# Filler matmuls on the tensor engine during idle stretches late in attention and before the expert phase

A Trainium2 kernel in raw Bass, reviewed for correctness before it was run.

## The reference

~~~python
import numpy as np
import jax
import jax.numpy as jnp
def _softmax(x, axis=-1):
    return jax.nn.softmax(x, axis=axis)
def _gelu(x):
    return jax.nn.gelu(x, approximate=True)
def _silu(x):
    return jax.nn.silu(x)
def _sigmoid(x):
    return jax.nn.sigmoid(x)
def _layernorm(x, axis=-1, eps=1e-05):
    m = jnp.mean(x, axis=axis, keepdims=True)
    v = jnp.var(x, axis=axis, keepdims=True)
    return (x - m) / jnp.sqrt(v + eps)
def _scatter_add(tgt, idx, src, axis=0):
    return tgt.at[idx].add(src)
def _segment_sum(src, seg, n):
    return jax.ops.segment_sum(src, seg, n)
kernel_name = 'mk_adaln_d1_jaxref_r8_998096'
def setup_inputs(seed: int=0):
    np.random.seed(seed)
    _w = jnp.asarray
    def _L0_attn_setup():
        import jax, jax.numpy as jnp
        import numpy as np
        D_MODEL = 128
        NUM_HEADS = 16
        D_K = D_MODEL // NUM_HEADS
        ROPE_THETA = 10000.0
        def _apply_rope(t):
            S, dk = (t.shape[-2], t.shape[-1])
            inv_freq = 1.0 / ROPE_THETA ** (jnp.arange(0, dk, 2) / dk)
            angles = jnp.outer(jnp.arange(S), inv_freq)
            cos = jnp.repeat(jnp.cos(angles), 2, axis=-1).astype(t.dtype)
            sin = jnp.repeat(jnp.sin(angles), 2, axis=-1).astype(t.dtype)
            t_even = t[..., 0::2]
            t_odd = t[..., 1::2]
            t_rot = jnp.stack([-t_odd, t_even], axis=-1).reshape(t.shape)
            return t * cos + t_rot * sin
        key = jax.random.key(seed)
        kx, kq, kk, kv, ko = jax.random.split(key, 5)
        B, S = (4, 256)
        std = (2.0 / (D_MODEL + D_MODEL)) ** 0.5
        def w(k):
            return jax.random.truncated_normal(k, -3.0, 3.0, (D_MODEL, D_MODEL), jnp.float32) * std
        return {'x': jax.random.normal(kx, (B, S, D_MODEL), jnp.float32), 'Wq': w(kq), 'Wk': w(kk), 'Wv': w(kv), 'Wo': w(ko)}
    _L0_attn_in = _L0_attn_setup()
    def _L0_ffn_setup():
        import jax, jax.numpy as jnp
        import numpy as np
        import math
        N_EXP = 8
        TOP_K = 2
        CAPACITY_FACTOR = 1.25
        def _capacity(num_tokens):
            cap = math.floor(TOP_K * CAPACITY_FACTOR * num_tokens / N_EXP)
            cap += cap % 2
            return int(cap)
        key = jax.random.key(seed)
        k1, k2, k3, k4 = jax.random.split(key, 4)
        B, C, d = (4, 128, 128)
        x = jax.random.normal(k1, (B, C, d), dtype=jnp.float32)
        w_g = jax.random.normal(k2, (d, N_EXP), dtype=jnp.float32) * 0.02
        c_fc = jax.random.normal(k3, (N_EXP, d, 4 * d), dtype=jnp.float32) * 0.02
        c_proj = jax.random.normal(k4, (N_EXP, 4 * d, d), dtype=jnp.float32) * 0.02
        return {'x': x, 'w_g': w_g, 'c_fc': c_fc, 'c_proj': c_proj}
    _L0_ffn_in = _L0_ffn_setup()
    _L0_c = _w((lambda *s: np.random.randn(*s).astype(np.float32) * 0.05)(1, 128))
    _L0_wmod = _w((lambda *s: np.random.randn(*s).astype(np.float32) * 0.05)(128, 6 * 128) * 128 ** (-0.5))
    _d = {'L0_attn_x': _L0_attn_in['x'], 'L0_attn_Wq': _L0_attn_in['Wq'], 'L0_attn_Wk': _L0_attn_in['Wk'], 'L0_attn_Wv': _L0_attn_in['Wv'], 'L0_attn_Wo': _L0_attn_in['Wo'], 'L0_ffn_w_g': _L0_ffn_in['w_g'], 'L0_ffn_c_fc': _L0_ffn_in['c_fc'], 'L0_ffn_c_proj': _L0_ffn_in['c_proj'], 'L0_c': _L0_c, 'L0_wmod': _L0_wmod}
    _x0 = _d['L0_attn_x']
    _d['L0_attn_x'] = jax.random.normal(jax.random.fold_in(jax.random.key(seed), 1), (1, 2048, 128), dtype=_x0.dtype)
    del _x0
    return _d
def reference(L0_attn_x, L0_attn_Wq, L0_attn_Wk, L0_attn_Wv, L0_attn_Wo, L0_ffn_w_g, L0_ffn_c_fc, L0_ffn_c_proj, L0_c, L0_wmod):
    def _L0_attn_ref(x, Wq, Wk, Wv, Wo):
        import jax, jax.numpy as jnp
        import numpy as np
        D_MODEL = 128
        NUM_HEADS = 16
        D_K = D_MODEL // NUM_HEADS
        ROPE_THETA = 10000.0
        def _apply_rope(t):
            S, dk = (t.shape[-2], t.shape[-1])
            inv_freq = 1.0 / ROPE_THETA ** (jnp.arange(0, dk, 2) / dk)
            angles = jnp.outer(jnp.arange(S), inv_freq)
            cos = jnp.repeat(jnp.cos(angles), 2, axis=-1).astype(t.dtype)
            sin = jnp.repeat(jnp.sin(angles), 2, axis=-1).astype(t.dtype)
            t_even = t[..., 0::2]
            t_odd = t[..., 1::2]
            t_rot = jnp.stack([-t_odd, t_even], axis=-1).reshape(t.shape)
            return t * cos + t_rot * sin
        B, S, D = x.shape
        H, dk = (NUM_HEADS, D_K)
        q = jnp.einsum('bsi,io->bso', x, Wq).reshape(B, S, H, dk).swapaxes(1, 2)
        k = jnp.einsum('bsi,io->bso', x, Wk).reshape(B, S, H, dk).swapaxes(1, 2)
        v = jnp.einsum('bsi,io->bso', x, Wv).reshape(B, S, H, dk).swapaxes(1, 2)
        q = _apply_rope(q)
        k = _apply_rope(k)
        scores = jnp.einsum('bhqd,bhkd->bhqk', q, k) / dk ** 0.5
        causal = jnp.tril(jnp.ones((S, S), dtype=bool))
        scores = jnp.where(causal, scores, -jnp.inf)
        attn = jax.nn.softmax(scores, axis=-1)
        out = jnp.einsum('bhqk,bhkd->bhqd', attn, v)
        out = out.swapaxes(1, 2).reshape(B, S, D)
        return jnp.einsum('bsi,io->bso', out, Wo)
    def _L0_ffn_ref(x, w_g, c_fc, c_proj):
        import jax, jax.numpy as jnp
        import numpy as np
        import math
        N_EXP = 8
        TOP_K = 2
        CAPACITY_FACTOR = 1.25
        def _capacity(num_tokens):
            cap = math.floor(TOP_K * CAPACITY_FACTOR * num_tokens / N_EXP)
            cap += cap % 2
            return int(cap)
        B, C, d = x.shape
        T = B * C
        cap = _capacity(T)
        xt = x.reshape(T, d)
        logits = xt @ w_g
        top_v, top_i = jax.lax.top_k(logits, TOP_K)
        full = jnp.full_like(logits, -jnp.inf)
        full = full.at[jnp.arange(T)[:, None], top_i].set(top_v)
        probs = jax.nn.softmax(full, axis=-1)
        exp_mask = jax.nn.one_hot(top_i, N_EXP, dtype=jnp.int32)
        exp_mask = jnp.transpose(exp_mask, (1, 0, 2))
        exp_rank = jnp.cumsum(exp_mask.reshape(TOP_K * T, N_EXP), axis=0) - 1
        exp_rank = exp_rank.reshape(TOP_K, T, N_EXP)
        exp_mask = exp_mask * (exp_rank < cap).astype(jnp.int32)
        exp_rank = jnp.sum(exp_mask * exp_rank, axis=-1)
        exp_weights = exp_mask.astype(x.dtype) * probs[None]
        rank_oh = jax.nn.one_hot(exp_rank, cap, dtype=x.dtype)
        cb_weight = jnp.einsum('kte,ktc->tec', exp_weights, rank_oh)
        sec_mask = (cb_weight != 0).astype(x.dtype)
        exp_batches = jnp.einsum('tec,td->ecd', sec_mask, xt)
        h = jax.nn.gelu(jnp.einsum('ecd,edf->ecf', exp_batches, c_fc), approximate=False)
        exp_out = jnp.einsum('ecf,efd->ecd', h, c_proj)
        out = cb_weight.reshape(T, N_EXP * cap) @ exp_out.reshape(N_EXP * cap, d)
        return out.reshape(B, C, d)
    x = L0_attn_x
    mod = (_silu(L0_c) @ L0_wmod).reshape(L0_c.shape[0], 6, 1, -1)
    sa, ca, ga, sb, cb, gb = (mod[:, 0], mod[:, 1], mod[:, 2], mod[:, 3], mod[:, 4], mod[:, 5])
    ga = (2 * (ga >= 0) - 1) * jnp.maximum(jnp.abs(ga), 0.25)
    gb = (2 * (gb >= 0) - 1) * jnp.maximum(jnp.abs(gb), 0.25)
    h = _layernorm(x, axis=-1) * (1 + ca) + sa
    x = x + ga * _L0_attn_ref(h, L0_attn_Wq, L0_attn_Wk, L0_attn_Wv, L0_attn_Wo)
    h = _layernorm(x, axis=-1) * (1 + cb) + sb
    x = x + gb * _L0_ffn_ref(h, L0_ffn_w_g, L0_ffn_c_fc, L0_ffn_c_proj)
    return x
_drawn_inputs = setup_inputs
def setup_inputs(seed=0):
    import zlib
    import numpy as np
    out = dict(_drawn_inputs(seed))
    spreads = {}
    factors = {'L0_attn_Wq': 2.929,
     'L0_attn_Wk': 2.835,
     'L0_ffn_w_g': 6.83,
     'L0_ffn_c_fc': 6.067,
     'L0_ffn_c_proj': 5.962}
    for name, (base, spread) in spreads.items():
        noise = np.random.default_rng([zlib.crc32(name.encode()), seed]).standard_normal(out[name].shape)
        drawn = base * np.exp(spread * noise) if base else spread * noise
        out[name] = jnp.asarray(drawn.astype(out[name].dtype))
    for name, factor in factors.items():
        out[name] = (out[name] * factor).astype(out[name].dtype)
    return out
~~~

## The kernel before

This version passed the check below.

Parts that the change does not touch are left out, as marked.

~~~python
import numpy as np
import concourse.bass as bass
from concourse import mybir
from contextlib import ExitStack
P = 128
S = 2048
D = 128
H = 16
DK = D // H
NT = S // P
QB = 512
NB = S // QB
TB = QB // P
GH = 4
NG = H // GH
NPAIR = H // 2
E = 8
TOPK = 2
F = 4 * D
NF = F // P
CAP = 2 * int(1.25 * S) // E
CT = CAP // P
NSLOT = E * CAP
ROW = D + 2
NOWHERE = 1e6
SCALE = float(DK) ** -0.5
EPS = 1e-5
TERMS = [(0, 1), (0, 2), (0, 0), (1, 0), (2, 0), (1, 1)]
ROWS = DK * len(TERMS)
KROWS = ROWS + 3
DW = 2
AW = 3
PR = 16
D_KIND = ("mod", "q", "k", "max", "norm", "wo", "logit", "rank")
A_KIND = ("xt", "v", "negmax", "ot", "h2t", "score")
QW = 256
NC = S // QW
UT = QW // P
NU = NC * NG
MB = 4
# ... lines 41 to 61 left out
BATCHES = [(TB * b, TB) for b in range(NB - 1)] + [(TB * (NB - 1), UT), (TB * (NB - 1) + UT, UT)]
BATCH_AFTER = {2 * b + 1: b for b in range(NB - 1)} | {NC - 2: NB - 1, NC - 1: NB}
ROUTES = [(0, TB * (NB - 1))] + BATCHES[NB - 1:]
LN_TILES = [slice(0, TB), slice(TB, 2 * TB), slice(2 * TB, NT)]
MAXR = ROUTES[0][1]
# ... lines 67 to 76 left out
LAUNCH_AT = {2: 4, 3: 12}
class Planner:
    ROW, COL, FULL = "row", "col", "full"
    SWITCH, DRAIN, SEEN = 0.1, 0.165, 0.095
    EXTRA = {"xt": (0.44, 0.65), "q": (1.72, 1.2), "k": (1.72, 1.2), "v": (0.86, 0.5), "norm": (0.88, 1.0),
             "ot": (0.44, 0.5), "wo": (0.86, 2.7), "h2t": (0.44, 0.65), "logit": (1.0, 5.0), "rank": (0.6, 6.0),
             "negmax": (0.12, 0.3)}
    def __init__(self):
        self.plan = [("ln", 0), ("xt", 0), ("mod", 0), ("ln", 1), ("xn", 1), ("ln", 2), ("q", 0), ("k", 0), ("xt", 1)]
        self.plan += [("rest", 0, n) for n in range(4)] + [("q", 1), ("k", 1), ("mod", 1)]
        self.plan += [("rest", 1, n) for n in range(4)] + [("v", 0), ("v", 1)]
        self.pe = self.dve = self.act = self.pool = 0.0
        self.mode = self.ROW
        self.d_free, self.a_free = [0.0] * DW, [0.0] * AW
        self.nd = self.na = 0
        self.exp_end, self.av_end, self.evac_end = [], [], {-1: 0.0}
# ... lines 93 to 95 left out
        self.unit = -1
    def switch(self, mode):
        return self.SWITCH if mode != self.mode else 0.0
    def issue(self, mode, at, busy):
        self.mode = mode
        self.pe = at + busy
        return self.pe + self.DRAIN + self.SEEN
    def d_start(self, mode, ready=0.0):
        return max(self.pe + self.switch(mode), self.d_free[self.nd % DW], ready)
    def a_start(self, banks, mode, ready=0.0):
        return max([self.pe + self.switch(mode), ready] + [self.a_free[(self.na + n) % AW] for n in range(banks)])
    def d_use(self, seen, pace, last):
        start = max(self.dve, seen)
        self.dve = start + pace
        self.d_free[self.nd % DW] = start + last + 0.06
        self.nd += 1
    def a_use(self, seen, pace, last):
# ... lines 113 to 117 left out
    def piece(self, u, n, at):
        pairs, i, k0, keys = max_pieces(u)[n]
        masked = k0 + keys == P * (i + 1)
        columns = len(pairs) * keys
        seen = self.issue(self.ROW, at, columns / 2400 + 0.004 * len(pairs) + 0.112 * masked * len(pairs))
        self.d_use(seen, 0.064 + columns / 480, 0.155 + columns / 480)
        self.plan.append(("max", u, n))
        if n == len(max_pieces(u)) - 1:
            self.plan.append(("maxend", u))
            self.dve += 0.3
            self.pool = max(self.pool, self.dve + 0.1) + 1.5
            self.chains.append([self.pool + 0.1, [("negmax", u)]])
    def scores(self, u, kt, a, at):
        wide = score_columns(u, kt)
        seen = self.issue(self.ROW, at, wide / 2400 + 0.008 + 0.224 * on_diagonal(u, kt))
        for half in range(2):
            self.exp_end.append(self.a_use(seen, 0.05 + wide / 1200, 0.17 + wide / 1200) + 0.06)
        self.plan.append(("score", u, kt, a))
    def av_time(self, part):
        u, kt, n = part
        _, lo, hi = key_columns(u, kt)[n]
        return (hi - lo) / 600 - 0.02
    def avs(self, part, at):
        u, kt, n = part
        seen = self.issue(self.COL, at, self.av_time(part))
        self.plan.append(("av",) + part)
        if n == 0:
            return
        self.av_end.append(seen)
        c, g = units()[u]
        if kt == c:
            self.plan.append(("evac", u))
            self.act = max(self.act, seen) + 0.27
            self.evac_end[u] = self.act + 0.18
            if g == NG - 1 and c in BATCH_AFTER:
                self.chains.append([self.act + 0.2, epilogue(BATCH_AFTER[c])])
    def chain_start(self, chain):
        step = chain[1][0]
        if step[0] == "logit" and any(s[0] == "scatter" and s[1] < step[1] for c in self.chains for s in c[1]):
            return float("inf")
        if step[0] in D_KIND:
            return self.d_start(self.FULL, chain[0])
        if step[0] in A_KIND:
            return self.a_start(1, self.FULL, chain[0])
        return max(self.pe, chain[0])
    def chain_step(self, chain, at):
        step = chain[1].pop(0)
        kind = step[0]
        self.plan.append(step)
        end = at
        if kind in D_KIND:
            busy, use = self.EXTRA[kind]
            self.d_use(self.issue(self.FULL, at, busy), use, use)
            end = self.dve + (2.0 if kind == "wo" else 0.1)
        elif kind in A_KIND:
            busy, use = self.EXTRA[kind]
            end = self.a_use(self.issue(self.FULL, at, busy), use, use + 0.1) + 0.1
            if kind == "negmax":
                self.score_ready[step[1]] = end + (FLIGHT_EARLY if step[1] < EARLY else FLIGHT)
# ... lines 177 to 185 left out
            self.rows_in[step[1]] = end + 14.0
        chain[0] = end
        if not chain[1]:
            self.chains.remove(chain)
    def run(self):
        pieces = [(u, n) for u in range(NU) for n in range(len(max_pieces(u)))]
        scores = [(u, kp, a) for u in range(NU) for kp in range(units()[u][0] + 1) for a in range(GH // 2)]
        groups = [(u, kp, n) for u in range(NU) for kp in range(units()[u][0] + 1) for n in range(2)]
        while pieces or scores:
            if pieces and pieces[0][0] > self.unit:
                self.unit = pieces[0][0]
                self.chains += [[self.pe, projections(b)] for b, first in LAUNCH_AT.items() if first == self.unit]
            never = float("inf")
            at_max = self.d_start(self.ROW) if pieces else never
            if pieces and pieces[0][1] == 0 and pieces[0][0] % (2 * NG) == 0 and pieces[0][0] >= 4 * NG:
                at_max = max(at_max, self.rows_in.get(pieces[0][0] // (2 * NG), never))
            at_score = never
            if scores:
                u, kt, a = scores[0]
                t = len(self.exp_end)
                if u in self.score_ready and (t < PR or len(self.av_end) > (t - PR + 1) // GH):
                    at_score = self.a_start(2, self.ROW, self.score_ready[u])
                    if t >= PR:
                        at_score = max(at_score, self.av_end[(t - PR + 1) // GH] - 0.4)
            chain = min(self.chains, key=lambda c: (self.chain_start(c), c[0])) if self.chains else None
            at_chain = self.chain_start(chain) if chain else never
            at_av, end_av = never, never
            done = len(self.av_end)
            if groups and len(self.exp_end) >= GH * (done + 1):
                at_av = max(self.pe + self.switch(self.COL), self.exp_end[GH * (done + 1) - 1])
                if groups[0][1:] == (0, 0):
                    at_av = max(at_av, self.evac_end[groups[0][0] - 1])
                end_av = at_av + self.av_time(groups[0]) + self.SWITCH
            soon = min(at_max, at_score, at_chain, at_av)
            if soon == never:
                raise ValueError("nothing can go on")
            near = soon + NEAR
            if at_chain <= near and at_chain - chain[0] > AGE:
                self.chain_step(chain, at_chain)
            elif self.mode == self.COL and at_av <= near and groups[0][2] and end_av <= min(at_score, at_max) + JOIN:
                self.avs(groups.pop(0), at_av)
            elif at_score <= near and self.act - at_score < CALM:
                self.scores(*scores.pop(0), at_score)
            elif at_score <= near and pieces and scores and pieces[0][0] - scores[0][0] > AHEAD:
                self.scores(*scores.pop(0), at_score)
            elif at_max <= near and (self.dve - at_max < CALM or at_score > near):
                self.piece(*pieces.pop(0), at_max)
            elif at_score <= near:
                self.scores(*scores.pop(0), at_score)
            elif at_chain <= near and (at_chain + 0.5 < min(at_score, at_max) + LATE or at_chain + 0.5 < min(at_score, at_max) or chain[1][0][0] == "negmax"):
                self.chain_step(chain, at_chain)
            elif at_av <= near and (end_av <= at_score + LATE and end_av <= at_max + LATE_D or min(at_score, at_max) == never):
                self.avs(groups.pop(0), at_av)
            elif min(at_max, at_score, at_chain) < never and min(at_max, at_score, at_chain) <= soon + HOLD:
                if at_score <= min(at_max, at_chain):
                    self.scores(*scores.pop(0), at_score)
                elif at_max <= at_chain:
                    self.piece(*pieces.pop(0), at_max)
                else:
                    self.chain_step(chain, at_chain)
            elif at_av < never:
                self.avs(groups.pop(0), at_av)
            elif at_chain < never:
                self.chain_step(chain, at_chain)
            elif at_score <= at_max:
                self.scores(*scores.pop(0), at_score)
            else:
                self.piece(*pieces.pop(0), at_max)
        for part in groups:
            self.avs(part, self.pe)
        while self.chains:
            chain = min(self.chains, key=self.chain_start)
            self.chain_step(chain, self.chain_start(chain))
        return self.plan
NEAR, CALM, LATE, LATE_D, HOLD, JOIN = 0.05, 1.0, 0.3, -0.2, 0.2, -1.0
FLIGHT, AGE = 4.2, 3.0
AHEAD = 4
FLIGHT_EARLY, EARLY = 6.0, 16
LOADS_FROM, GATES_FROM, ZEROS_FROM = 16, 23, 8
GET_AFTER = (1, 2)
class Steps:
    def __init__(self):
        self.plan = Planner().run()
        self.dring = {s: n for n, s in enumerate(x for x in self.plan if x[0] in D_KIND)}
        self.aring, self.areads, self.tile = {}, {}, {}
        self.bank_use = []
        for s in self.plan:
            if s[0] not in A_KIND:
                continue
            self.aring[s] = len(self.bank_use)
            if s[0] != "score":
                self.areads[s] = len(self.areads) + 1
                self.bank_use.append(("read", self.areads[s]))
                continue
            _, u, kp, a = s
            for half in range(2):
                self.tile[u, kp, 2 * a + half] = len(self.tile)
                self.bank_use.append(("exp", len(self.tile)))
def block_kernel(nc, x, Wq, Wk, Wv, Wo, w_g, c_fc, c_proj, c, wmod, cos_t, sin_t, pad_t, out):
    f32, bf16, u32 = mybir.dt.float32, mybir.dt.bfloat16, mybir.dt.uint32
    ALU, ACT, AX = mybir.AluOpType, mybir.ActivationFunctionType, mybir.AxisListType
    st = Steps()
    plan, dring, aring = st.plan, st.dring, st.aring
    q_rows = nc.dram_tensor("q_rows", (H, ROWS, S), bf16)
    k_rows = nc.dram_tensor("k_rows", (H, ROWS, S), bf16)
    slots_x = nc.dram_tensor("slots_x", (NSLOT, ROW), f32)
    parts_y = nc.dram_tensor("parts_y", (TOPK * S, D), f32)
    ctx = ExitStack()
    with ctx:
        def sb(name, shape, dt=f32):
            return ctx.enter_context(nc.sbuf_tensor(name, shape, dt))
        def sem(name):
            return ctx.enter_context(nc.semaphore(name))
        X = sb("X", [P, NT, D])
        XN = sb("XN", [P, NT, ROW])
        hT = sb("hT", [P, S])
        KS = sb("KS", [P, NPAIR, S], bf16)
        QP = sb("QP", [P, NPAIR, 2, QB], bf16)
        VX = sb("VX", [P, NT, H, DK + 1])
        PRB = sb("PRB", [P, PR, QB])
        part_set = sb("part_set", [P, 2, 2, 3, QB], bf16)
        CS = sb("CS", [P, 2, S])
        W1 = CS[:, :, :].rearrange("p a s -> p (a s)").rearrange("p (e f) -> p e f", e=E)
        W2 = sb("W2", [P, E, NF, D])
        OT = sb("OT", [P, NG, QB])
        RT = sb("RT", [P, 2, 3, QB])
# ... lines 312 to 314 left out
        MODB = sb("MODB", [P, 2, D])
# ... lines 316 to 318 left out
        sign = sb("sign", [P, D])
        stats = sb("stats", [P, NT, 6])
        mv = sb("mv", [P, 2, NT, 2])
        veps = sb("veps", [P, NT])
        half = sb("half", [P, NT])
        rstd = sb("rstd", [P, 2, NT])
        shift = sb("shift", [P, 2, NT])
        ident = sb("ident", [P, P])
        mask_i = sb("mask_i", [P, 2, P], bf16)
# ... lines 328 to 337 left out
        LG = sb("LG", [P, MAXR, E])
# ... lines 339 to 349 left out
        back_to = sb("back_to", [P, E, CT], u32)
        row_id = sb("row_id", [P, TOPK, NT])
        row_u = sb("row_u", [P, TOPK, NT], u32)
        wt = sb("wt", [P, 3, MAXR])
        empty = sb("empty", [P, CT, ROW])[:, :, :]
        XK = sb("XK", [P, MAXR, ROW])
        On = sb("On", [P, TB, D])
        XK_late = RT[:, 0, :, :].rearrange("p r q -> p (r q)")[:, 0:(NT - MAXR) * ROW].rearrange("p (t d) -> p t d", d=ROW)
        OnT = sb("OnT", [P, QB])
        flat = KS[:, :, :].rearrange("p a s -> p (a s)").bitcast(f32)
        XB = flat[:, 0:2 * CT * ROW].rearrange("p (n t d) -> p n t d", n=2, t=CT)
        XBT = flat[:, 3 * CAP:5 * CAP].rearrange("p (n s) -> p n s", n=2)
        YB = flat[:, 5 * CAP:7 * CAP].rearrange("p (n t d) -> p n t d", n=2, t=CT)
        flatq = QP[:, :, :, :].rearrange("p h a s -> p (h a s)").bitcast(f32)
        flatp = PRB[:, :, :].rearrange("p a b -> p (a b)")
        HG = [half[:, 0:NF * CAP].rearrange("p (f s) -> p f s", f=NF) for half in (flatq, flatp[:, TOPK * NT * D:])]
        GY = flatp[:, 0:TOPK * NT * D].rearrange("p (k t d) -> p k t d", k=TOPK, t=NT)
        WK = ctx.enter_context(nc.psum_tensor("work", [P, 2 * DW, QB], f32))
        SC = [ctx.enter_context(nc.psum_tensor(f"score{i}", [P, QB], f32)) for i in range(3)]
        AV = ctx.enter_context(nc.psum_tensor("av", [P, QB], f32))
# ... lines 370 to 389 left out
        modt_ok, modb_ok = sem("modt_ok"), sem("modb_ok")
        d_full, d_free = [sem(f"d_full{i}") for i in range(DW)], [sem(f"d_free{i}") for i in range(DW)]
        a_full, a_read = [sem(f"a_full{i}") for i in range(AW)], sem("a_read")
        roped, parts_ok = sem("roped"), sem("parts_ok")
# ... lines 394 to 398 left out
        diff_ok, ediff_ok, oh_ok, rows_ok = (sem(n) for n in ("diff_ok", "ediff_ok", "oh_ok", "rows_ok"))
        scattered, xk_ok = sem("scattered"), sem("xk_ok")
        xb_in = [sem(f"xb_in{i}") for i in range(2)]
        xbt_ps, xbt_ok = sem("xbt_ps"), sem("xbt_ok")
# ... lines 403 to 409 left out
        def wait_full(eng, step):
            if step[0] in D_KIND:
                r = dring[step]
                eng.wait_ge(d_full[r % DW], 2 * (r // DW + 1))
                return WK[:, 2 * (r % DW):2 * (r % DW) + 2, :]
            r = aring[step]
            eng.wait_ge(a_full[r % AW], r // AW + 1)
            return SC[r % AW]
        def wait_read(eng, step):
            if step[0] in D_KIND:
                eng.wait_ge(d_free[dring[step] % DW], dring[step] // DW + 1)
            else:
                eng.wait_ge(a_read, st.areads[step])
# ... lines 423 to 425 left out
        def slot_free(step):
            return d_free[dring[step] % DW]
        def xk_tiles(first, nt):
            if first < MAXR:
# ... lines 430 to 441 left out
        PUTS = 16 * 6
# ... lines 443 to 451 left out
        def _(sp):
# ... lines 453 to 512 left out
            def reload_q(b, t):
                sp.wait_ge(exped, t + 1)
                sp.wait_ge(qk_put[b], PUTS)
                for par in range(2):
                    sp.dma_start(QP[64 * par:64 * par + ROWS, :, b % 2, :],
                                 q_pairs[par, :, :, QB * b:QB * (b + 1)]).then_inc(qk_got[b], 16)
            def load_w2(n):
                two = slice(2 * n, 2 * n + 2)
# ... lines 521 to 527 left out
            def fill_parts(n):
                rows = slice(n * CT * P, min((n + 1) * CT, TOPK * NT) * P)
                dst = parts_y[rows, :].rearrange("(t p) d -> p t d", p=P)
                sp.dma_start(dst, empty[:, 0:min(CT, TOPK * NT - n * CT), 0:D]).then_inc(parts_zero, 16)
            loads = [(load_w2, n) for n in range(E // 2)]
            loads += [(load_w1, n) for n in range(E // 2)] + [(fill_parts, n) for n in range(TOPK * NT // CT + 1)]
# ... lines 534 to 560 left out
            assert went >= len(loads)
            sp.wait_ge(scattered, 16 * TOPK * NT)
            for e in range(E):
                if e >= 2:
# ... lines 565 to 581 left out
        def _(pool):
# ... lines 583 to 630 left out
            for s in plan:
# ... lines 632 to 702 left out
                elif s[0] == "scatter":
# ... lines 704 to 708 left out
                    if b >= 1 and m == 0:
                        pool.wait_ge(scattered, 16 * (TOPK * first))
                    k, t = 1 - m // nt, m % nt
                    row = XN[:, first + t, :] if k == 0 else xk_tiles(first + t, 1)[:, 0, :]
                    g.indirect_dma_start(out=slots_x[:, :],
                                         out_offset=bass.IndirectOffsetOnAxis(
                                             ap=put_at[:, b % 2, k * nt + t:k * nt + t + 1], axis=0),
                                         in_=row, in_offset=None, bounds_check=NSLOT - 1,
                                         oob_is_err=False).then_inc(scattered, 16)
            pool.wait_ge(parts_zero, 16 * (TOPK * NT // CT + 1))
            for e in range(E):
                if e < E - 1:
# ... lines 721 to 823 left out
        def _(dve):
# ... lines 825 to 830 left out
            for s in plan:
# ... lines 832 to 968 left out
                elif kind == "rank":
# ... lines 970 to 1018 left out
                    if b >= 2:
                        dve.wait_ge(scattered, 16 * TOPK * ROUTES[b - 1][0])
                    v.tensor_copy(put_at[:, b % 2, 0:TOPK * nt], slot_s[:, 2, 0:TOPK * nt]).then_inc(dve_step, 1)
                    n[0] += 1
# ... lines 1023 to 1028 left out
            for e in range(E + 1):
                if e < E:
                    dve.wait_ge(xbt_ps, e + 1)
                    if e >= 2:
                        for i in range(2):
                            dve.wait_ge(up_full[i], (e - 1) * NF // 2)
                    v.tensor_scalar(XBT[:, e % 2, 0:QB], SC[0][:, :], modT[:, 3:4], modT[:, 2:3],
                                    ALU.mult, ALU.add).then_inc(xbt_ok, 1)
                    v.tensor_scalar(XBT[:, e % 2, QB:CAP], SC[1][:, 0:CAP - QB], modT[:, 3:4], modT[:, 2:3],
                                    ALU.mult, ALU.add).then_inc(xbt_ok, 1)
                    dve.wait_ge(xb_in[e % 2], 16 * (e // 2 + 1))
# ... lines 1040 to 1042 left out
                    dve.wait_ge(yb_out[(E - 1) % 2], 16 * CT * ((E - 1) // 2))
                    for t in range(CT):
                        dve.wait_ge(last_ps, t + 1)
                        v.tensor_tensor(YB[:, (E - 1) % 2, t, :], last_bank(t),
                                        XB[:, (E - 1) % 2, t, D + 1:D + 2].to_broadcast([P, D]),
                                        ALU.mult).then_inc(last_ok, 1)
                elif e >= 1:
                    f = e - 1
                    dve.wait_ge(down_ps, f + 1)
                    if f >= 2:
                        dve.wait_ge(yb_out[f % 2], 16 * CT * (f // 2))
                    v.tensor_tensor(YB[:, f % 2, 0:4, :], AV[:, :].rearrange("p (t d) -> p t d", t=4),
                                    XB[:, f % 2, 0:4, D + 1:D + 2].to_broadcast([P, 4, D]), ALU.mult).then_inc(dve_step, 1)
                    v.tensor_tensor(YB[:, f % 2, 4, :], SC[2][:, 0:D],
                                    XB[:, f % 2, 4, D + 1:D + 2].to_broadcast([P, D]), ALU.mult).then_inc(dve_step, 1)
                    n[0] += 2
                    dve.wait_ge(dve_step, n[0])
                    dve.sem_inc(yb_ok, 1)
            for b in range(NB):
                tiles = slice(TB * b, TB * (b + 1))
                dve.wait_ge(parts_in[b], 16 * TOPK)
                chain(v.tensor_tensor(X[:, tiles, :], X[:, tiles, :], GY[:, 0, tiles, :], ALU.add))
                v.tensor_tensor(X[:, tiles, :], X[:, tiles, :], GY[:, 1, tiles, :], ALU.add).then_inc(out_ok, 1)
        @block.tensor
        def _(pe):
            t_ = nc.tensor
            def take(step):
                r = dring[step]
                if r >= DW:
                    pe.wait_ge(d_free[r % DW], r // DW)
                return WK[:, 2 * (r % DW):2 * (r % DW) + 2, :], d_full[r % DW]
            def take_bank(step, n=0):
                r = aring[step] + n
                if r >= AW:
                    wait_bank(pe, r - AW)
                return SC[r % AW], a_full[r % AW]
            pe.wait_ge(const_ok, 1)
            for s in plan:
                kind = s[0]
                if kind == "mod":
                    w, ok = take(s)
                    w = w[:, 0, :]
                    pe.wait_ge(silu_ok, 1)
                    pe.wait_ge(wm_in, 16)
                    if s[1] == 0:
                        for n, i in enumerate((0, 1, 3, 4)):
                            last = t_.matmul(w[:, n:n + 1], wm[:, i * D:(i + 1) * D], silu_b[:, 0:1],
                                             start=True, stop=True)
                    else:
                        for n, i in enumerate((2, 5)):
                            last = t_.matmul(w[:, n * D:(n + 1) * D], silu_b[:, :], wm[:, i * D:(i + 1) * D],
                                             start=True, stop=True)
                    last.then_inc(ok, 2)
                elif kind == "xt":
                    b = s[1]
                    w, ok = take_bank(s)
                    pe.wait_ge(xn_ok, TB * (b + 1))
                    for t in range(TB):
                        last = t_.transpose(w[:, t * P:(t + 1) * P], XN[:, TB * b + t, 0:D], ident[:, :])
                    last.then_inc(ok, 1)
                elif kind in ("q", "k"):
                    b = s[1]
                    w, ok = take(s)
                    wait_read(pe, ("xt", b))
                    pe.wait_ge(rot_ok, 4)
                    for n in range(2):
                        t_.matmul(w[:, n, :], wsb[:, 4 * n + (kind == "k"), :], hT[:, QB * b:QB * (b + 1)],
                                  start=True, stop=True).then_inc(ok, 1)
                elif kind == "v":
                    b = s[1]
                    w, ok = take_bank(s)
                    wait_read(pe, ("xt", b))
                    pe.wait_ge(w_in, 16 * 2)
                    for t in range(TB):
                        last = t_.matmul(w[:, t * P:(t + 1) * P], hT[:, (TB * b + t) * P:(TB * b + t + 1) * P],
                                         wsb[:, 2, :], start=True, stop=True)
                    last.then_inc(ok, 1)
                elif kind == "max":
# ... lines 1121 to 1132 left out
                    for n, a in enumerate(pairs):
                        done = n == len(pairs) - 1
                        for half in range(2):
                            rows = slice(64 * half, 64 * half + ROWS)
                            last = t_.matmul(w[:, half, n * keys:(n + 1) * keys],
                                             QP[rows, 2 * g + a, b % 2, (i % TB) * P:(i % TB + 1) * P],
                                             KS[rows, 2 * g + a, k0:k0 + keys], start=True, stop=not ends)
                            if done and not ends:
                                last.then_inc(ok, 1)
                        for part in range(2 if ends else 0):
                            for half in range(2):
                                rows = slice(64 * half, 64 * half + 64)
                                last = t_.matmul(w[:, half, (n + 1) * keys - P:(n + 1) * keys], mask_i[rows, part, :],
                                                 mask_c[rows, part, :], start=False, stop=part == 1)
                                if done and part == 1:
                                    last.then_inc(ok, 1)
                elif kind == "negmax":
# ... lines 1150 to 1152 left out
                    for i in range(UT):
                        last = t_.transpose(w[0:3 * GH, 0:QW // 2].bitcast(bf16)[:, i * P:(i + 1) * P],
                                            nmp[:, u % MB, i].rearrange("p n r a -> p (n r a)"), identb)
                    last.then_inc(ok, 1)
                elif kind == "score":
# ... lines 1158 to 1164 left out
                    for n, (at, lo, hi) in enumerate(key_columns(u, kp)):
                        kt, q0 = 2 * kp + n, QW * (c % 2)
                        for half, (w, ok) in enumerate(banks):
                            rows = slice(64 * half, 64 * half + KROWS)
                            last = t_.matmul(w[:, at:at + hi - lo], KS[rows, 2 * g + a, kt * P:(kt + 1) * P],
                                             QP[rows, 2 * g + a, c // 2 % 2, q0 + lo:q0 + hi], start=True,
                                             stop=not on_diagonal(u, kp))
                            if n == 1 and not on_diagonal(u, kp):
                                last.then_inc(ok, 1)
                        for part in range(2 if on_diagonal(u, kp) else 0):
                            for half, (w, ok) in enumerate(banks):
                                rows = slice(64 * half, 64 * half + 64)
                                last = t_.matmul(w[:, at:at + P], mask_c[rows, part, :], mask_i[rows, part, :],
                                                 start=False, stop=part == 1)
                                if n == 1 and part == 1:
                                    last.then_inc(ok, 1)
                elif kind == "av":
# ... lines 1182 to 1192 left out
                    for j in range(GH):
                        last = t_.matmul(AV[32 * j:32 * j + DK + 1, to + lo:to + hi], VX[:, 2 * kp + n, GH * g + j, :],
                                         PRB[:, st.tile[u, kp, j] % PR, at:at + hi - lo], start=(kp == 0 and n == 0),
                                         stop=(kp == c and n == 1), skip_group_check=True)
                    if n == 1:
                        last.then_inc(av_ok, 1)
                elif kind == "norm":
# ... lines 1200 to 1202 left out
                    for n in range(2):
                        q = (BATCHES[b][0] + t + n) % TB * P
                        for g in range(NG):
                            last = t_.transpose(w[:, n, g * P:(g + 1) * P], OT[:, g, q:q + P], ident[:, :])
                        last.then_inc(ok, 1)
                elif kind == "ot":
                    b = s[1]
                    w, ok = take_bank(s)
                    for t in range(BATCHES[b][1]):
                        if t % 2 == 0:
                            wait_read(pe, ("norm", b, t))
                        last = t_.transpose(w[:, t * P:(t + 1) * P], On[:, on_tile(b, t), :], ident[:, :])
                    last.then_inc(ok, 1)
                elif kind == "wo":
# ... lines 1217 to 1221 left out
                    for t in range(BATCHES[b][1]):
                        last = t_.matmul(w[:, t * P:(t + 1) * P], OnT[:, on_tile(b, t) * P:(on_tile(b, t) + 1) * P], wsb[:, 3, :],
                                         start=True, stop=True)
                    last.then_inc(ok, 2)
                elif kind == "h2t":
# ... lines 1227 to 1229 left out
                    for t in range(BATCHES[b][1]):
                        last = t_.transpose(w[:, t * P:(t + 1) * P], XN[:, BATCHES[b][0] + t, 0:D], ident[:, :])
                    last.then_inc(ok, 1)
                elif kind == "logit":
                    b = s[1]
                    w, ok = take(s)
                    w = w[:, 0, :]
                    wait_read(pe, ("h2t", b + NB - 2))
                    pe.wait_ge(wg_in, 16)
                    first, nt = ROUTES[b]
                    for t in range(nt):
                        last = t_.matmul(w[:, t * E:(t + 1) * E], hT[:, (first + t) * P:(first + t + 1) * P],
                                         wg[:, :], start=True, stop=True)
                    last.then_inc(ok, 2)
                elif kind == "rank":
                    w, ok = take(s)
                    w = w[:, 0, :]
                    pe.wait_ge(oh_ok, s[1] + 1)
                    n_oh = E * TOPK * ROUTES[s[1]][1]
                    oh = OH_s[:, 0:n_oh]
                    t_.matmul(w[:, 0:n_oh], before[:, :], oh, start=True, stop=True)
                    t_.matmul(w[:, n_oh:2 * n_oh], ones[:, :], oh, start=True, stop=True).then_inc(ok, 2)
            def turn(e):
                pe.wait_ge(xb_in[e % 2], 16 * (e // 2 + 1))
                if e == 0:
                    pe.wait_ge(exped, len(st.tile))
                else:
                    pe.wait_ge(xbt_ok, 2 * e)
                for t in range(CT):
                    dst = SC[0][:, t * P:(t + 1) * P] if t < 4 else SC[1][:, 0:P]
                    last = t_.transpose(dst, XB[:, e % 2, t, 0:D], ident[:, :])
                last.then_inc(xbt_ps, 1)
            for r in range(len(dring) - DW, len(dring)):
                pe.wait_ge(d_free[r % DW], r // DW + 1)
            for r in range(len(st.bank_use) - AW, len(st.bank_use)):
                wait_bank(pe, r)
            pe.wait_ge(w1_in, 16 * E // 2)
            pe.wait_ge(w2_ok, E)
            pe.wait_ge(evaced, NU)
            turn(0)
            for e in range(E):
                pe.wait_ge(xbt_ok, 2 * (e + 1))
                for f in range(NF):
                    m = e * NF + f
                    if m >= 2:
                        pe.wait_ge(up_free[m % 2], m // 2)
                    for i in range(2):
                        last = t_.matmul(WK[:, 2 * (m % 2) + i, 0:CAP // 2], W1[:, e, f * P:(f + 1) * P],
                                         XBT[:, e % 2, i * CAP // 2:(i + 1) * CAP // 2], start=True, stop=True)
                    last.then_inc(up_full[m % 2], 1)
                if e + 1 < E:
                    turn(e + 1)
                for i in range(2):
                    pe.wait_ge(up_free[i], (e + 1) * NF // 2)
                if e >= 1:
                    pe.wait_ge(yb_ok, e)
                for t in range(CT):
                    dst = AV[:, t * D:(t + 1) * D] if t < 4 else SC[2][:, 0:D]
                    if e == E - 1:
                        dst = last_bank(t)
                    for f in range(NF):
                        last = t_.matmul(dst, HG[e % 2][:, f, t * P:(t + 1) * P], W2[:, e, f, :],
                                         start=(f == 0), stop=(f == NF - 1))
                    if e == E - 1:
                        last.then_inc(last_ps, 1)
                if e < E - 1:
                    last.then_inc(down_ps, 1)
_INS = ["L0_attn_x", "L0_attn_Wq", "L0_attn_Wk", "L0_attn_Wv", "L0_attn_Wo", "L0_ffn_w_g", "L0_ffn_c_fc",
        "L0_ffn_c_proj", "L0_c", "L0_wmod"]
def rotary_tables():
    inv = (1.0 / np.float32(10000.0) ** (np.arange(0, DK, 2, dtype=np.float32) / np.float32(DK))).astype(np.float32)
    ang = np.outer(np.arange(S, dtype=np.float32), inv).astype(np.float32)
    cos, sin = (np.repeat(f(ang).astype(np.float32), 2, axis=-1).T for f in (np.cos, np.sin))
    return np.ascontiguousarray(np.tile(cos, (H, 1))), np.ascontiguousarray(np.tile(sin, (H, 1)))
def kernel(**inputs):
    import concourse.bacc as _bacc
# ... lines 1306 to 1312 left out
    import ml_dtypes
    pad = np.zeros((64 - ROWS, NPAIR * S), ml_dtypes.bfloat16)
    pad[0:3] = 1.0
    arrays["pad_rows"] = pad
    for name, a in arrays.items():
        args.append(nc.dram_tensor(name, a.shape, _mybir.dt.from_np(a.dtype), kind="ExternalInput").ap())
    args.append(nc.dram_tensor("out_dram", (1, S, D), _mybir.dt.float32, kind="ExternalOutput").ap())
# ... lines 1320 to 1323 left out
~~~

## The change

The change keeps the tensor engine's clock up through stretches where it would otherwise wait. Once all row-maximum pieces are issued, and while score steps remain, the planner puts a `("warm",)` step into the plan wherever the next real step starts more than `2 * WARM` later. The tensor engine answers with a matmul whose result nobody uses, written into the work slot that the next D step will overwrite. After the plan, nine more such matmuls run once all rows are scattered, to fill the time until the first expert's rows arrive, so that the expert matmuls start at full rate.

~~~diff
--- before.py
+++ after.py
@@ -218,8 +218,12 @@
                 end_av = at_av + self.av_time(groups[0]) + self.SWITCH
             soon = min(at_max, at_score, at_chain, at_av)
             if soon == never:
                 raise ValueError("nothing can go on")
+            if not pieces and soon > self.pe + 2 * WARM:
+                self.plan.append(("warm",))
+                self.issue(self.ROW, self.pe + self.switch(self.ROW), WARM)
+                continue
             near = soon + NEAR
             if at_chain <= near and at_chain - chain[0] > AGE:
                 self.chain_step(chain, at_chain)
             elif self.mode == self.COL and at_av <= near and groups[0][2] and end_av <= min(at_score, at_max) + JOIN:
@@ -260,8 +264,9 @@
 NEAR, CALM, LATE, LATE_D, HOLD, JOIN = 0.05, 1.0, 0.3, -0.2, 0.2, -1.0
 FLIGHT, AGE = 4.2, 3.0
 AHEAD = 4
 FLIGHT_EARLY, EARLY = 6.0, 16
+WARM, WARM_FIRST = 0.22, 9
 LOADS_FROM, GATES_FROM, ZEROS_FROM = 16, 23, 8
 GET_AFTER = (1, 2)
 class Steps:
     def __init__(self):
@@ -1075,11 +1080,19 @@
                 r = aring[step] + n
                 if r >= AW:
                     wait_bank(pe, r - AW)
                 return SC[r % AW], a_full[r % AW]
+            def warm(r):
+                if r >= DW:
+                    pe.wait_ge(d_free[r % DW], r // DW)
+                t_.matmul(WK[:, 2 * (r % DW), :], KS[0:ROWS, 0, 0:P], KS[0:ROWS, 0, 0:QB], start=True, stop=True)
             pe.wait_ge(const_ok, 1)
+            used = 0
             for s in plan:
                 kind = s[0]
+                used += kind in D_KIND
+                if kind == "warm":
+                    warm(used)
                 if kind == "mod":
                     w, ok = take(s)
                     w = w[:, 0, :]
                     pe.wait_ge(silu_ok, 1)
@@ -1265,8 +1278,11 @@
                 wait_bank(pe, r)
             pe.wait_ge(w1_in, 16 * E // 2)
             pe.wait_ge(w2_ok, E)
             pe.wait_ge(evaced, NU)
+            pe.wait_ge(scattered, 16 * TOPK * NT)
+            for _ in range(WARM_FIRST):
+                warm(used)
             turn(0)
             for e in range(E):
                 pe.wait_ge(xbt_ok, 2 * (e + 1))
                 for f in range(NF):
~~~

## The check

The check is the build for the chip, then a run in the instruction-level simulator with its race detector on. The run must end, and the outputs must be finite and agree with the reference within bounds. The ways it can end:

A. it passes
B. a data race: two accesses to the same memory (SBUF, PSUM or DRAM) that nothing orders, a PSUM bank conflict among them
C. a semaphore race: a wait that different increments can meet, or an increment or clear that is not ordered with a wait and can change what the wait sees
D. deadlock or hang: instructions wait on each other for ever, whether the build finds the cycle, the simulator stops, or the run times out
E. NaN or inf turns up in an output or on the way
F. wrong values: finite, but they differ from the reference by more than the check allows
G. a read of memory that was never written or still holds another tile's data, or an access out of bounds
H. the build refuses the kernel: no space, an operand or instruction that the hardware rules do not allow, or a check of the builder such as low-precision accumulation
I. the chip stops the program with an error

## The review, before the run

**Operands of `warm`, end of plan (highest risk).** Every filler matmul reads `KS[0:ROWS, 0, 0:P]` and `KS[0:ROWS, 0, 0:QB]`. After attention, that memory is not only `KS`. The kernel defines `flat = KS[...].bitcast(f32)` and `XB = flat[:, 0:2 * CT * ROW]`.

- With `CAP` = 640, `CT` = 5 and `ROW` = 130, `XB[:, 0]` covers fp32 columns 0 to 649 of each partition.
- `KS[:, 0, 0:512]` in bf16 is fp32 columns 0 to 255. It lies wholly inside `XB[:, 0]`, in tiles t = 0 and 1, on partitions 0 to 47.

The writer of `XB[:, 0]` is the load that raises `xb_in[0]`. It belongs to the SP loop right after `sp.wait_ge(scattered, 16 * TOPK * NT)`, and the visible guard in that loop applies only to `e >= 2`. In the old version this wait was sufficient. The last scatter depends on the last batch's rank, logit, Wo, evacuation and scores, so every read of `KS` had finished.

The new code adds reads after that point. The tensor engine executes `pe.wait_ge(scattered, 16 * TOPK * NT)`, the same semaphore and the same value 512, and then nine `warm(used)`. SP and the tensor engine are released by the same event, and nothing orders one after the other.

- `turn(0)` waits for `xb_in[0]`, but only after the nine reads.
- No filler matmul increments anything, so SP has nothing of theirs to wait on.

In time they overlap as well. Nine matmuls of about 0.22 µs last about 2 µs, and longer with a cold clock. The Trainium skill, "DMA: Bandwidth & Descriptors", gives about 2 µs of fixed cost for a DMA, mostly completion. The DMA write and the PE reads of the same bytes are therefore unordered. The discarded products do not change the output, but the race detector looks at accesses. Hidden SP lines could hold another wait for e = 0, but the old code needed none.

**`warm` inside the plan.** These steps are emitted only when `pieces` is empty and before the loop ends, so real scores follow them on the tensor engine. Batch 0's keys were loaded and waited for by earlier max steps, so the operands are initialised. The final scatter comes after those scores, so `XB` cannot overwrite these reads. Safe.

**PSUM slot.** `used` counts the D steps already passed, so it is the next ring index. `warm(r)` waits `d_free[r % DW] >= r // DW`, exactly as `take` does. The previous reader of that slot is done, and the next D step overwrites it with `start=True` on the same engine. At the end, both slots have been waited for (`r // DW + 1`). The expert matmuls follow in program order. Safe.

**Semaphore counts.** Fillers do not touch `d_full` or `d_free`, so ring counts are unchanged. `scattered` reaches 16·2·16 = 512, so the new wait can be met. It adds no cycle, because `xb_in[0]` already depended on it.

**Planner.** Each filler advances `self.pe` by at least 0.22 towards a finite `soon`, so the `continue` cannot loop for ever. `dring` and `aring` filter by kind, so repeated `("warm",)` tuples do no harm. The order of later steps may shift, but the readiness conditions still govern them. Loops on other engines that are not shown could trip on a one-element tuple; the visible ones branch on `s[0]`.

**Shapes.** lhsT is [48, 128], rhs is [48, 512], and the fp32 output is [128, 512], one full bank. Both operands start at partition 0. Legal.

**Numerics.** The products are never read, so even odd bit patterns seen as bf16 would not reach an output.

**Least trusted place:** the nine `warm(used)` calls after `pe.wait_ge(scattered, 16 * TOPK * NT)`, against the first load into `XB[:, 0]`.

A 8%, B 84%, C 1%, D 2%, E 1%, F 1%, G 1%, H 2%, I 0%

Forecast: B.

## The result

The version failed with a data race.

~~~text
RaceCondition: Single-core race (core 0)
READ(KS) without proper synchronization with prior op WRITE(KS) that updates xb_in0 to 16, but this READ only waited on xb_in0 >= 0. The prior op is SDMA packets on HWDGE queue of SP (qSPDynamicHW) engines 0,1,2,3,4,5,6,7,8,9,10,11,12,13,14,15 (#156 on engine 0).
Prior Instruction I-269 :  SP DMACopy wait:S[scattered]>=512 out=[dt.float32@KS_set:[[8192, 128], [130, 5], [1, 130]]] in=[dt.float32@slots_x_set:[[130, 128], [16640, 5], [1, 130]]] queue=qSPDynamicHW mode=Copy oob_is_err=True cce_op=AluOpType.bypass single_packet=False ant_dge_precooked=True  update:S[xb_in0]+=16
Current Instruction I-10207 :  PE Matmult wait:S[d_free1]>=158 out=[dt.float32@work_set+1024:[[2048, 128], [1, 512]]] in=[dt.bfloat16@KS_set:[[16384, 48], [1, 512]], dt.bfloat16@KS_set:[[16384, 48], [1, 128]]] start_tensor_calc=True stop_tensor_calc=True tile_size=(64, 128) tile_position=(0, 0) 
~~~

## The repair

A later version passed the same check. Against the failing version:

~~~diff
--- before.py
+++ after.py
@@ -1078,19 +1078,19 @@
                 return WK[:, 2 * (r % DW):2 * (r % DW) + 2, :], d_full[r % DW]
             def take_bank(step, n=0):
                 r = aring[step] + n
                 if r >= AW:
                     wait_bank(pe, r - AW)
                 return SC[r % AW], a_full[r % AW]
             def warm(r):
                 if r >= DW:
                     pe.wait_ge(d_free[r % DW], r // DW)
-                t_.matmul(WK[:, 2 * (r % DW), :], KS[0:ROWS, 0, 0:P], KS[0:ROWS, 0, 0:QB], start=True, stop=True)
+                t_.matmul(WK[:, 2 * (r % DW), :], parts(0, 2, 0)[0:ROWS, 0:P], parts(0, 2, 0)[0:ROWS, :], start=True, stop=True)
             pe.wait_ge(const_ok, 1)
             used = 0
             for s in plan:
                 kind = s[0]
                 used += kind in D_KIND
                 if kind == "warm":
                     warm(used)
                 if kind == "mod":
                     w, ok = take(s)
~~~

## Why

**The fault.** It lies in the nine fillers placed after the plan:

`pe.wait_ge(scattered, 16 * TOPK * NT)` / `for _ in range(WARM_FIRST):` / `warm(used)`

At this point `warm` still reads `KS[0:ROWS, 0, 0:P]` and `KS[0:ROWS, 0, 0:QB]`. That memory is being given to another tensor view. `flat` is `KS` bitcast to fp32, and `XB = flat[:, 0:2 * CT * ROW]...` starts at its first byte.

**The overlap.** `CAP` is 640, so `CT` is 5, and `ROW` is 130. The load of the first expert's rows writes 5 × 130 = 650 fp32 columns from offset 0 on 128 partitions. The tool prints this as `[[8192, 128], [130, 5], [1, 130]]`. The filler reads 512 bf16 columns from offset 0, which are fp32 columns 0 to 255, on 48 partitions: `[[16384, 48], [1, 512]]`. Every byte the filler reads is one the DMA writes.

**The order.** SP runs `sp.wait_ge(scattered, 16 * TOPK * NT)`, which is 16 · 2 · 16 = 512, and then issues the load. The tool shows that wait on the DMA as `wait:S[scattered]>=512`. The tensor engine waits for the same value and then starts the fillers.

One event releases both sides, and neither waits for the other. The first printed wait that orders PE after the load is `pe.wait_ge(xb_in[e % 2], ...)` inside `turn`, and `turn(0)` comes after the fillers. Hence the message: the write raises `xb_in0` to 16, and the read had only waited for `xb_in0 >= 0`.

**Why a tail filler and not one in the plan.** In-plan fillers are emitted inside `while pieces or scores` with `pieces` empty. Score steps therefore follow them on PE, and the last scatter depends on those scores. The load, which needs `scattered` at 512, cannot precede them. The printed wait `d_free1>=158` and the output at `work_set+1024` both fit `warm(317)`: 317 % 2 = 1, so the bank starts at element 2 · 512, and 317 // 2 = 158.

**The repair.** The one changed line makes `warm` read `parts(0, 2, 0)` in place of `KS`. It cures the race, because the tail fillers no longer read through `KS`, whose bytes the expert loads write. It does not add a wait, and it keeps the fillers where they fill time. A wait on `xb_in[0]` before them would also give an order (not run), but the fillers would then start after the rows had arrived and could not fill the time until then.

The definition of `parts` is among the lines left out. Its name and use suggest a view of `part_set`, a separate `sb` tensor from which the printed lines derive no second view. That its operand is written in time, and not rewritten beside the fillers, rests on the passing run.

The in-plan fillers change operand too, because they share the helper. The planner's branch, `WARM`, `used`, the `d_free` wait and the `scattered` wait are unchanged and had no part in the cure.

**Not settled.** The message does not say which of the nine fillers was caught, nor whether the DMA's bytes had landed by then. Whether later checks of the failing version would have passed is not shown.

## On a chip

The outputs would probably survive on a chip: the filler may read half-replaced rows, but a read does not disturb the load, and its product in `WK` is discarded, since the following expert matmuls write there with `start=True`. This rests on the code and on the Trainium skill, "PSUM — Partial Sum Buffer", by which a matmul that starts a group overwrites instead of adding. The lines that read `WK` afterwards are not all shown, and no chip run is.

## The review in hindsight

The review was right. The deciding step was to ask what the bytes of `KS` hold at the point of the new reads, rather than what the name says. It found `XB` at the same offset and worked out "fp32 columns 0 to 255" inside "fp32 columns 0 to 649". The tool's two access patterns show just this.

The second step was to see that the added wait orders PE after the scatters but not against SP: "SP and the tensor engine are released by the same event, and nothing orders one after the other." It also placed `xb_in[0]` correctly, in `turn(0)`, after the reads.

Its separation of the in-plan fillers from the tail ones holds as well, since the score steps behind the former feed the last scatter. It allowed for a hidden SP wait and gave a reason why none was likely, that the old code needed none; the printed DMA carries no wait but the one on `scattered`. No real flaw is visible.

## What to carry to other kernels

When a change adds a read whose value is thrown away, check its operands as strictly as any other: the detector judges accesses, not uses. Look up every view laid over the operand's memory, and ask which of them is live at the new place in program order. Two engines that wait for the same semaphore value are not ordered against each other by that wait. A new reader after the old last use of a buffer needs either an order with the buffer's next writer or memory that nobody rewrites.
